# A change to a kernel

A Trainium2 kernel in raw Bass. Each change is traced through the code before it is run; then its result is given, and at the end why.

## The inputs

The reference program's inputs, by name, type and shape:

~~~text
x: float32 [6250, 128]
src: int32 [200000]
dst: int32 [200000]
edge_attr_16: float32 [200000, 16]
edge_weight: float32 [200000]
L0_gnn_w_q: float32 [128, 128]
L0_gnn_w_k: float32 [128, 128]
L0_gnn_w_v: float32 [128, 128]
L0_gnn_w_o: float32 [128, 128]
L0_gnn_b_o: float32 [128]
L1_gnn_W_rel: float32 [128, 128]
L1_gnn_b_rel: float32 [128]
L1_gnn_W_root: float32 [128, 128]
L2_gnn_W_self: float32 [2, 128, 128]
L2_gnn_b_self: float32 [2, 128]
L2_gnn_W_neigh: float32 [2, 128, 128]
L2_gnn_b_neigh: float32 [2, 128]
L2_gnn_layer_bias: float32 [2, 128]
L2_gnn_W_agg: float32 [128, 128]
L2_gnn_b_agg: float32 [128]
L3_gnn_W: float32 [4, 128, 32]
L3_gnn_a_l: float32 [4, 32, 1]
L3_gnn_a_r: float32 [4, 32, 1]
L3_gnn_bias: float32 [128]
~~~

## The kernel

This version passes the check below. Parts that the changes do not touch are left out, as marked.

~~~python
from contextlib import ExitStack
import concourse.bass as bass
from concourse import mybir
P = 128
N = 6250
E = 200000
D = 128
EDGE_ATTRS = 16
TILES = -(-E // P)
BLOCKS = -(-N // P)
GROUP = 7
GROUPS = BLOCKS // GROUP
RING = 16
HALF = RING // 2
STEPS = -(-(TILES + BLOCKS - 1) // RING) * RING
ITERS = STEPS // RING
CHUNKS = -(-(STEPS + RING) // P)
COLS = CHUNKS * P
AGG_W = 132
HEADS0, DH0 = 8, 16
HEADS3, DH3 = 4, 32
# ... lines 22 to 24 left out
ROW3 = HEADS3 * (DH3 + 2)
SPAN_ITERS = -(-E // (P * RING))
# ... lines 27 to 32 stand in the diff
RUN0 = [RING * i for i in ITER0]
EDGE0 = [P * RING * i for i in ITER0]
E_PAD = EDGE0[NC]
# ... lines 36 to 40 left out
QCOLS = 2 * P
assert max(QITERS) * QRING <= QCOLS and all(n % 4 == 0 for n in SPAN)
REC = HEADS3 + 1
PAD_DST = 20000.0
# ... lines 45 to 47 left out
AX = mybir.AxisListType.X
# ... lines 49 to 52 left out
(KV, QUERY, OUT0, ROOT, REL, SELF2A, NEIGH2A, SELF2B, NEIGH2B, AGG2, HEADS) = range(11)
PASSES = 11
def build(nc, x, src, dst, edge_attr, edge_weight, w, out, debug=None):
    ctx = ExitStack()
    with ctx:
        def sb(name, shape, dt=F32):
            return ctx.enter_context(nc.sbuf_tensor(name, shape, dt))
        def sem(name):
            return ctx.enter_context(nc.semaphore(name))
        def dram(name, shape, dt=F32):
# ... lines 63 to 66 left out
        head_table = dram("head_table", [BLOCKS * P, ROW3])
        right_table = dram("right_table", [BLOCKS * P, HEADS3])
# ... lines 69 to 72 left out
        X = sb("X", [P, BLOCKS, D])
        H = sb("H", [P, BLOCKS, D])
        scratch = sb("scratch", [P, BLOCKS * D + BLOCKS * AGG_W])
        R = scratch[:, 0:BLOCKS * D].rearrange("p (b f) -> p b f", f=D)
        AGG = scratch[:, BLOCKS * D:].rearrange("p (b f) -> p b f", f=AGG_W)
        step_table = sb("step_table", [P, 4, COLS])
        S_SRC, S_PLACE, S_W, S_W0 = range(4)
# ... lines 80 to 82 left out
        scaled = sb("scaled", [P, HALF, AGG_W])
        onehot = sb("onehot", [P, HALF, P])
# ... lines 85 to 90 stand in the diff
        ones = sb("ones", [P, P])
        epst = sb("epst", [P, 1])
        cnt = sb("cnt", [P, BLOCKS])
        inv_mean0 = sb("inv_mean0", [P, BLOCKS])
        inv_mean2 = sb("inv_mean2", [P, BLOCKS])
        W = {k: sb(f"w_{k}", [P, D]) for k in
             ("q", "k", "v", "o", "rel", "root", "self0", "self1", "neigh0", "neigh1", "agg", "heads", "left", "right")}
        bias = {k: sb(f"b_{k}", [P, D]) for k in
                ("o", "rel", "self0", "neigh0", "layer0", "self1", "neigh1", "layer1", "agg", "out")}
# ... lines 100 to 102 left out
        block_no = sb("block_no", [P, BLOCKS - 1])
        step_no = sb("step_no", [P, CHUNKS])
        cmp = sb("cmp", [P, (BLOCKS - 1) * CHUNKS])
# ... lines 106 to 111 left out
        tri = sb("tri", [P, P])
        before = sb("before", [P, 3, BLOCKS])
        first_edge = sb("first_edge", [P, BLOCKS], I32)
        w_lr = sb("w_lr", [P, 2 * HEADS3])
        right = sb("right", [P, BLOCKS, HEADS3])
        right0 = sb("right0", [P, NC, HEADS3])
        zeros = sb("zeros", [P, E_PAD // P * HEADS3 // 16])
# ... lines 119 to 126 left out
        block_start = sb("block_start", [P, BLOCKS - 1])
        quad_last_i = sb("quad_last_i", [P, NC], I32)
        quad_last = sb("quad_last", [P, NC])
        quad_count = sb("quad_count", [P, NC])
        quad_base = sb("quad_base", [P, NC])
        quad_b = sb("quad_b", [P, 2, NC])
        quad_t = sb("quad_t", [P, 2, NC])
        quad_over = sb("quad_over", [P, 2, NC])
        quad_i = sb("quad_i", [P, 2, 2, NC], I32)
        quad_row = sb("quad_row", [1, 2, NC * QCOLS], I32)
        quad_off = sb("quad_off", [P, NC, QCOLS])
        seam_i = sb("seam_i", [P, NC - 1], I32)
        seam = sb("seam", [P, 3, NC - 1])
        seam_b = sb("seam_b", [P, NC - 1], I32)
        seam_place = sb("seam_place", [P, NC - 1, P])
        quad_rec = sb("quad_rec", [P, QRING, 4 * REC])
        quad_place = sb("quad_place", [P, 2, 4])
        HT = scratch[:, 0:BLOCKS * ROW3].rearrange("p (b h f) -> p b h f", h=HEADS3, f=DH3 + 2)
# ... lines 145 to 161 left out
        run_src = piece(E_PAD // P + RING).bitcast(I32)
        run_dst = piece(E_PAD // P + 2 * NC).bitcast(I32)
        logw = piece(E_PAD // P)
        right_b = piece(SM * HEADS3)
        ps = [ctx.enter_context(nc.psum_tensor(f"ps{i}", [P, 1024], F32)) for i in range(4)]
# ... lines 167 to 170 left out
        consts = sem("consts")
# ... lines 172 to 183 left out
        step_table_ready = sem("step_table_ready")
# ... lines 185 to 192 stand in the diff
        lin_transposed = sem("lin_transposed")
        lin_turned = sem("lin_turned")
        lin_product = sem("lin_product")
        lin_used = sem("lin_used")
        idx_staged = sem("idx_staged")
        row_landed = [sem(f"row_landed{j}") for j in range(RING)]
# ... lines 199 to 201 left out
        block_added = sem("block_added")
        agg_cleared = sem("agg_cleared")
        agg_done = sem("agg_done")
        out_stored = sem("out_stored")
# ... lines 206 to 211 stand in the diff
        heads_stored = sem("heads_stored")
        right_stored = sem("right_stored")
        runs_padded = sem("runs_padded")
# ... lines 215 to 232 left out
        quads_loaded = sem("quads_loaded")
        quads_counted = sem("quads_counted")
        quads_summed = sem("quads_summed")
        quads_ready = sem("quads_ready")
        offsets_ready = sem("offsets_ready")
        offsets_spread = sem("offsets_spread")
# ... lines 239 to 245 left out
        quad_partial = sem("quad_partial")
# ... lines 247 to 253 stand in the diff
        tail = E - full_tiles * P
        def tiled(a, width):
# ... lines 256 to 262 left out
        LOGITS = H[:, 0:CHUNKS, :]
# ... lines 264 to 269 stand in the diff
            return bass.AP(tensor=a.tensor, offset=first, ap=[[step, n], [1, 1]])
# ... lines 271 to 273 left out
        def _(sp):
# ... lines 275 to 326 left out
            for layer in range(4):
                if layer == 2:
                    sp.wait_ge(quads_ready, 1)
                    for i in range(2):
                        for c in range(NC):
                            sp.dma_start(quad_d[i][:, c * QCOLS:(c + 1) * QCOLS].rearrange("a (k p) -> p (a k)", p=P),
                                         quad_i[:, i, :, c], allow_slow_non_contiguous=True).then_inc(quad_rows_stored, 16)
                    sp.wait_ge(quad_rows_stored, 16 * 2 * NC)
                    for i in range(2):
# ... lines 336 to 351 stand in the diff
                more = min(E, EDGE0[c + 1]) - EDGE0[c] - full * SPAN[c]
                for a_, t_, o_ in ((src, run_src, RUN0[c]), (dst, run_dst, RUN0[c] + 2 * c + 1), (edge_weight, logw, RUN0[c])):
# ... lines 354 to 361 left out
                             allow_slow_non_contiguous=True).then_inc(runs_loaded, 16)
# ... lines 363 to 368 stand in the diff
                sp.dma_start(right_b[:, 0:SPAN[c] * HEADS3],
# ... lines 370 to 403 left out
        def _(pool):
# ... lines 405 to 428 left out
            def gathers(layer, table):
                pool.wait_ge(table_stored, 16 * GROUPS * (layer + 1))
                with pool.Fori(0, ITERS) as k:
                    for j in range(RING):
                        if j % HALF == 0:
                            pool.wait_ge(idx_staged, k * 2 + (2 * (ITERS + 1) * layer + j // HALF + 1))
                            pool.wait_ge(row_scaled, k * RING + (STEPS * layer + j + HALF))
                            pool.sem_inc(round_open, 1)
                        pool.indirect_dma_start(out=rows[:, j, 0:D], out_offset=None, in_=table,
                                                in_offset=bass.IndirectOffsetOnAxis(ap=idx_stage[:, j:j + 1], axis=0))\
# ... lines 439 to 452 stand in the diff
                                        bounds_check=BLOCKS * P - 1, oob_is_err=False).then_inc(right0_loaded, 16)
            pool.wait_ge(heads_stored, 16 * GROUPS)
            def run_gathers(k):
                for j in range(RING):
                    if j % HALF == 0:
                        half = j // HALF
                        pool.wait_ge(idx_staged, k * 2 + (2 * (ITERS + 1) * 4 + half + 1))
# ... lines 460 to 468 left out
                run_gathers(k)
# ... lines 470 to 504 stand in the diff
                        by = 1.0 if weights is None else step_table[:, weights, bass.ds(k * RING + j, 1)]
                        act.activation(scaled[:, j % HALF, 0:D], rows[:, j, 0:D], ACT.Copy, scale=by)\
# ... lines 507 to 538 stand in the diff
            act.wait_ge(lin_used, GROUPS * PASSES + 1)
            def stage_run(n, half):
                n = n * RING + half * HALF
                act.copy(idx_stage[:, half * HALF:(half + 1) * HALF],
                         run_src[:, n:n + HALF] if isinstance(n, int) else run_src[:, bass.ds(n, HALF)]).then_inc(idx_staged, 1)
# ... lines 544 to 557 left out
            def exponentials(c):
                act.wait_ge(exponents_ready, c + 1)
                w4 = record[c % 2].rearrange("p (t r) -> p t r", r=REC)[:, 0:SPAN[c], 0:HEADS3]
                act.activation(w4, w4, ACT.Exp).then_inc(alphas_ready, 1)
# ... lines 562 to 567 stand in the diff
# ... lines 568 to 575 left out
        def _(pe):
# ... lines 577 to 582 left out
            for c in range(CHUNKS):
                pe.wait_ge(step_rows_ready, c + 1)
                if c >= 2:
                    pe.wait_ge(step_table_ready, c - 1)
                for k in range(4):
                    mm = pe.transpose(ps[c % 2][:, k * P:(k + 1) * P], GATHER_STEPS[:, c, k, :], ident[:, :])
# ... lines 589 to 652 stand in the diff
            for c in range(NC):
                pe.wait_ge(carries_ready, c + 1)
                for i in range(6):
                    mm = pe.transpose(ps[1 + i // 4][0:HEADS3, (i % 4) * P:(i % 4 + 1) * P], carry[:, i, :], ident[:, :])
                mm.then_inc(carries_turned, 1)
# ... lines 658 to 677 left out
        def _(dve):
            done = [0]
            class Chain:
                def __init__(self, per=0, g=None):
                    self.base, self.n, self.per, self.g = done[0], 0, per, g
                def then(self, ins):
                    ins.then_inc(ve, 1)
                    self.n += 1
                    if self.g is None:
                        done[0] += 1
                        dve.wait_ge(ve, self.base + self.n)
                    else:
                        dve.wait_ge(ve, self.g * self.per + (self.base + self.n))
                def close(self):
                    assert self.n == self.per
                    done[0] += self.per * GROUPS
            def bc(a, n):
                return a.rearrange("p (j a) -> p j a", a=1).to_broadcast([P, a.shape[-1], n])
            def flat(a):
                return a.rearrange("p j f -> p (j f)")
            def grp(t, g, w=D):
                return t[:, bass.ds(g * GROUP, GROUP), 0:w]
            def pg(i, w=D):
# ... lines 701 to 726 stand in the diff
                    for half in range(2):
# ... lines 728 to 740 stand in the diff
            dve.sem_inc(lin_used, 1)
# ... lines 742 to 806 left out
            dve.wait_ge(step_turned, CHUNKS)
# ... lines 808 to 822 stand in the diff
            c.then(dve.reciprocal(inv_mean0[:, :], inv_mean0[:, :]))
# ... lines 824 to 834 stand in the diff
                v = flat(grp(H, g)).rearrange("p (h d) -> p h d", d=DH0)
                c.then(dve.tensor_tensor(v, v, bc(sc, DH0), ALU.mult))
                dve.sem_inc(lin_used, 1)
            c.close()
            with dve.Fori(0, GROUPS) as g:
                c = Chain(1 + NORM_OPS, g)
                products(OUT0, g)
                c.then(dve.tensor_tensor(grp(X, g), grp(X, g), pg(1), ALU.add))
# ... lines 843 to 909 stand in the diff
                c.then(dve.tensor_tensor(cen, pg(1), grp(R, g), ALU.add))
                c.then(dve.scalar_tensor_tensor(out=grp(X, g), in0=cen, scalar=0.0, in1=grp(X, g), op0=ALU.max, op1=ALU.add))
                dve.sem_inc(lin_used, 1)
# ... lines 913 to 920 stand in the diff
                    dve.sem_inc(lin_used, 1)
# ... lines 922 to 928 stand in the diff
# ... lines 929 to 932 left out
                    dve.sem_inc(lin_used, 1)
# ... lines 934 to 944 stand in the diff
                products(AGG2, g)
                c.then(dve.tensor_tensor(grp(X, g), grp(X, g), pg(1), ALU.add))
                dve.sem_inc(lin_used, 1)
# ... lines 948 to 951 left out
            with dve.Fori(0, GROUPS) as g:
# ... lines 953 to 959 left out
                dve.sem_inc(heads_ready, 1)
                dve.sem_inc(lin_used, 1)
# ... lines 962 to 973 stand in the diff
# ... lines 974 to 976 left out
            dve.wait_ge(heads_stored, 16 * GROUPS)
# ... lines 978 to 1133 left out
~~~

## The check

Each version is built for the chip and then run in the instruction-level simulator with its race detector on. The run must end, and the outputs must be finite and agree with the reference within bounds. A version can fail by a data race, a semaphore race, a deadlock, NaN or inf, wrong values, a read of memory that it has not written, or a refusal by the build. The simulator fills memory that was never written with NaN and refuses most reads of bytes that still belong to an earlier tile.

## Change 1, to the kernel above

~~~diff
--- before.py
+++ after.py
@@ -27,6 +27,7 @@
 BIG = 1e38
 CHUNK_ITERS = (30, 28, 24, SPAN_ITERS - 82)
 NC = len(CHUNK_ITERS)
+AT_STARTS, AT_QUADS = 40, 60
 SPLIT = 6
 SPAN = [RING * i for i in CHUNK_ITERS]
 ITER0 = [sum(CHUNK_ITERS[:c]) for c in range(NC + 1)]
@@ -85,6 +86,8 @@
         work = sb("work", [P, 4, GROUP * D])
         stage, turned, cen, sq = (work[:, i, :].rearrange("p (j f) -> p j f", f=D) for i in range(4))
         small = sb("small", [P, 8, GROUP * HEADS0])
+        stats = sb("stats", [P, GROUP, 6])
+        moments = sb("moments", [P, GROUP, 2])
         iota = sb("iota", [P, P])
         pidx = sb("pidx", [P, 1])
         ident = sb("ident", [P, P])
@@ -185,8 +188,11 @@
         blocks_stored = sem("blocks_stored")
         blocks_loaded = sem("blocks_loaded")
         ve = sem("ve")
+        norm_stats = sem("norm_stats")
         norm_sum = sem("norm_sum")
         norm_root = sem("norm_root")
+        norm_scaled = sem("norm_scaled")
+        normed = sem("normed")
         table_ready = sem("table_ready")
         table_stored = sem("table_stored")
         lin_staged = sem("lin_staged")
@@ -206,6 +212,7 @@
         out_ready = sem("out_ready")
         zeroed = sem("zeroed")
         right_cleared = sem("right_cleared")
+        cnt_ready = sem("cnt_ready")
         starts_summed = sem("starts_summed")
         starts_ready = sem("starts_ready")
         heads_ready = sem("heads_ready")
@@ -247,7 +254,7 @@
         quad_added = sem("quad_added")
         quad_placed = sem("quad_placed")
         quad_scaled = sem("quad_scaled")
-        SCALED0, PARTIAL0, ADDED0 = RING, HALF, 4
+        SCALED0, PARTIAL0, ADDED0 = RING, HALF, 2
         full_tiles = E // P
         fullc = full_tiles // P
         rest = full_tiles - fullc * P
@@ -264,6 +271,9 @@
         ATTR = [(slice(3 * i, 3 * i + 3), (i % 2) * 3 * EAW) for i in range(4)] + [(slice(12, 13), 0)]
         GATHER_STEPS = scratch[:, 0:CHUNKS * 4 * P].rearrange("p (c k e) -> p c k e", k=4, e=P)
         diag = work[:, 2:4, :].rearrange("p i f -> p (i f)")[:, 0:2 * NC * P].rearrange("p (i m) -> p i m", m=P)
+        def step_sum(j, width):
+            at = j % 2 * 512
+            return ps[3][:, at:at + width]
         def grp_of(t, g):
             return t[:, bass.ds(g * GROUP, GROUP), :]
         def every(a, first, step, n):
@@ -336,16 +346,12 @@
                         sp.dma_start(quad_row[:, i, :], quad_d[i]).then_inc(quad_row_loaded, 16)
                 rows_d = tables[layer].rearrange("(g j p) f -> g p j f", p=P, j=GROUP)
                 with sp.Fori(0, GROUPS) as g:
-                    sp.wait_ge(table_ready, g + (GROUPS * layer + 1))
+                    if layer < 3:
+                        sp.wait_ge(normed, g + (GROUPS * layer + 2))
+                    else:
+                        sp.wait_ge(table_ready, g + 1)
                     sp.dma_start(rows_d[bass.ds(g, 1), :, :, :].rearrange("a p j f -> (a p) j f"),
                                  H[:, bass.ds(g * GROUP, GROUP), :]).then_inc(table_stored, 16)
-            heads_d = head_table.rearrange("(g j p) f -> g p j f", p=P, j=GROUP)
-            with sp.Fori(0, GROUPS) as g:
-                sp.wait_ge(heads_ready, g + 1)
-                sp.dma_start(heads_d[bass.ds(g, 1), :, :, :].rearrange("a p j f -> (a p) j f"),
-                             HT[:, bass.ds(g * GROUP, GROUP), :, :].rearrange("p j h f -> p j (h f)")).then_inc(heads_stored, 16)
-            sp.wait_ge(heads_ready, GROUPS)
-            sp.dma_start(right_table.rearrange("(b p) h -> p b h", p=P), right[:, :, :]).then_inc(right_stored, 16)
             sp.wait_ge(runs_padded, 1)
             for c in range(NC):
                 full = min(P, (E - EDGE0[c]) // SPAN[c])
@@ -363,6 +369,13 @@
                 n = min(P, (E - 1 - EDGE0[c]) // SPAN[c])
                 sp.dma_start(run_dst[0:n, o_ + SPAN[c] + 1:o_ + SPAN[c] + 2], every(dst, EDGE0[c] + SPAN[c], SPAN[c], n),
                              allow_slow_non_contiguous=True).then_inc(runs_loaded, 16)
+            heads_d = head_table.rearrange("(g j p) f -> g p j f", p=P, j=GROUP)
+            with sp.Fori(0, GROUPS) as g:
+                sp.wait_ge(heads_ready, g + 1)
+                sp.dma_start(heads_d[bass.ds(g, 1), :, :, :].rearrange("a p j f -> (a p) j f"),
+                             HT[:, bass.ds(g * GROUP, GROUP), :, :].rearrange("p j h f -> p j (h f)")).then_inc(heads_stored, 16)
+            sp.wait_ge(heads_ready, GROUPS)
+            sp.dma_start(right_table.rearrange("(b p) h -> p b h", p=P), right[:, :, :]).then_inc(right_stored, 16)
             sp.wait_ge(right_scattered, 16 * BLOCKS)
             sp.wait_ge(quad_row_loaded, 32)
             def load_right(c):
@@ -439,14 +452,16 @@
                             .then_inc(row_landed[j], 16)
             for layer in range(4):
                 gathers(layer, tables[layer])
-            pool.wait_ge(right_stored, 16)
             pool.wait_ge(right_cleared, 16)
             pool.wait_ge(starts_ready, 1)
             for b in range(BLOCKS):
+                if b % GROUP == 0:
+                    pool.wait_ge(heads_ready, b // GROUP + 1)
                 pool.indirect_dma_start(out=right_edges, out_offset=bass.IndirectOffsetOnAxis(ap=first_edge[:, b:b + 1], axis=0),
                                         in_=right[:, b, :], in_offset=None, bounds_check=E_PAD - 1, oob_is_err=False)\
                     .then_inc(right_scattered, 16)
             pool.wait_ge(dst0_ready, 1)
+            pool.wait_ge(right_stored, 16)
             for c in range(NC):
                 pool.indirect_dma_start(out=right0[:, c, :], out_offset=None, in_=right_table,
                                         in_offset=bass.IndirectOffsetOnAxis(ap=dst0[:, c:c + 1], axis=0),
@@ -470,35 +485,52 @@
         @block.scalar
         def _(act):
             act.sem_inc(row_scaled, SCALED0)
-            for s in (lin_staged, lin_turned):
+            for s in (lin_staged, lin_turned, normed):
                 act.sem_inc(s, 1)
-            def root(g, n):
+            def norm(g, n):
                 act.wait_ge(norm_sum, g + (GROUPS * n + 1))
-                act.activation(small[:, 3, 0:GROUP], small[:, 2, 0:GROUP], ACT.Sqrt, bias=epst[:, 0:1],
-                               scale=1.0 / D).then_inc(norm_root, 1)
-            def turn(p, source, ready, base, roots=None):
-                with act.Fori(0, GROUPS) as g:
-                    act.wait_ge(ready, g + (base + 1))
-                    act.wait_ge(lin_transposed, g + (GROUPS * p + 1))
-                    act.copy(stage, source[:, bass.ds(g * GROUP, GROUP), 0:D]).then_inc(lin_staged, 1)
-                    act.wait_ge(lin_transposed, g + (GROUPS * p + 2))
-                    act.wait_ge(lin_product, g + (GROUPS * p + 1))
-                    act.copy(turned.rearrange("p j f -> p (j f)"), ps[0][:, 0:GROUP * D]).then_inc(lin_turned, 1)
-                    if roots is not None:
-                        root(g, roots)
-            def turn_agg(p, layers, roots=None):
+                act.activation(small[:, 3, 0:GROUP], moments[:, :, 1], ACT.Sqrt, bias=epst[:, 0:1]).then_inc(norm_root, 1)
+                act.wait_ge(norm_scaled, g + (GROUPS * n + 1))
+                for j in range(GROUP):
+                    b = bass.ds(g * GROUP + j, 1)
+                    ins = act.activation(H[:, b, :].rearrange("p a f -> p (a f)"), X[:, b, :].rearrange("p a f -> p (a f)"),
+                                         ACT.Relu, bias=small[:, 5, j:j + 1], scale=small[:, 4, j:j + 1])
+                ins.then_inc(normed, 1)
+            def turn_group(g, p, source, ready, base):
+                act.wait_ge(ready, g + (base + 1))
+                act.wait_ge(lin_transposed, g + (GROUPS * p + 1))
+                at = g * GROUP
+                src_ = source[:, at:at + GROUP, 0:D] if isinstance(g, int) else source[:, bass.ds(at, GROUP), 0:D]
+                act.copy(stage, src_).then_inc(lin_staged, 1)
+                act.wait_ge(lin_transposed, g + (GROUPS * p + 2))
+                act.wait_ge(lin_product, g + (GROUPS * p + 1))
+                act.copy(turned.rearrange("p j f -> p (j f)"), ps[0][:, 0:GROUP * D]).then_inc(lin_turned, 1)
+            def turn(p, source, ready, base, n=None):
+                if n is None:
+                    with act.Fori(0, GROUPS) as g:
+                        turn_group(g, p, source, ready, base)
+                    return
+                turn_group(0, p, source, ready, base)
+                with act.Fori(0, GROUPS - 1) as g:
+                    turn_group(g + 1, p, source, ready, base)
+                    norm(g, n)
+                with act.Fori(GROUPS - 1, GROUPS) as g:
+                    norm(g, n)
+            def turn_agg(p, layers, n=None):
                 act.wait_ge(agg_done, layers)
-                turn(p, AGG, lin_used, GROUPS * p, roots)
+                turn(p, AGG, lin_used, GROUPS * p, n)
             def stage_indices(layer, k, half):
                 act.copy(idx_stage[:, half * HALF:(half + 1) * HALF],
                          step_table[:, S_SRC, bass.ds(k * RING + half * HALF, HALF)] if not isinstance(k, int)
                          else step_table[:, S_SRC, k * RING + half * HALF:k * RING + (half + 1) * HALF])\
                     .then_inc(idx_staged, 1)
-            def scale(layer, weights):
-                act.wait_ge(step_table_ready, CHUNKS)
-                stage_indices(layer, 0, 0)
-                stage_indices(layer, 0, 1)
-                with act.Fori(0, ITERS) as k:
+            def first_indices(layer):
+                if layer:
+                    act.wait_ge(idx_staged, 2 * (ITERS + 1) * layer)
+                for half in range(2):
+                    stage_indices(layer, 0, half)
+            def scale(layer, weights, p, ready, base):
+                def body(k):
                     for j in range(RING):
                         act.wait_ge(row_landed[j], k * 16 + (16 * (ITERS * layer + 1)))
                         act.wait_ge(partial_ready, k * RING + (STEPS * layer + j + 1))
@@ -507,32 +539,37 @@
                             .then_inc(row_scaled, 1)
                         if j % HALF == HALF - 1:
                             stage_indices(layer, k + 1, j // HALF)
+                with act.Fori(0, GROUPS) as k:
+                    body(k)
+                    turn_group(k, p, H, ready, base)
+                with act.Fori(GROUPS, ITERS) as k:
+                    body(k)
             act.wait_ge(logits_ready, 5)
             act.activation(TR[:, :, 3, :], LOGITS, ACT.Sigmoid).then_inc(sigmoid_ready, 1)
             act.wait_ge(sigmoid_ready, 1)
             act.sem_inc(tile_rows_ready, 1)
             with act.Fori(0, GROUPS) as g:
-                root(g, 0)
+                norm(g, 0)
             act.wait_ge(tile_rows_stored, 16)
             for c in range(CHUNKS):
                 act.wait_ge(step_turned, c + 1)
                 act.copy(step_table[:, :, c * P:(c + 1) * P],
                          ps[c % 2][:, 0:4 * P].rearrange("p (k s) -> p k s", k=4)).then_inc(step_table_ready, 1)
-            turn(KV, H, table_ready, 0)
-            scale(0, S_W0)
+            first_indices(0)
+            scale(0, S_W0, KV, normed, 1)
+            first_indices(1)
             turn_agg(QUERY, 1)
-            turn(OUT0, H, lin_used, GROUPS * QUERY + 1, roots=1)
-            turn(ROOT, H, table_ready, GROUPS)
-            scale(1, None)
-            turn_agg(REL, 2, roots=2)
-            turn(SELF2A, H, table_ready, 2 * GROUPS)
-            scale(2, S_W)
+            turn(OUT0, H, lin_used, GROUPS * QUERY + 1, n=1)
+            scale(1, None, ROOT, normed, GROUPS + 1)
+            first_indices(2)
+            turn_agg(REL, 2, n=2)
+            scale(2, S_W, SELF2A, normed, 2 * GROUPS + 1)
+            first_indices(3)
             turn_agg(NEIGH2A, 3)
-            turn(SELF2B, H, table_ready, 3 * GROUPS)
-            scale(3, S_W)
+            scale(3, S_W, SELF2B, lin_used, GROUPS * NEIGH2A + 1)
             turn_agg(NEIGH2B, 4)
-            turn(AGG2, H, lin_used, GROUPS * (NEIGH2B) + 1, roots=3)
-            turn(HEADS, H, table_ready, 4 * GROUPS)
+            turn(AGG2, H, lin_used, GROUPS * NEIGH2B + 1, n=3)
+            turn(HEADS, H, normed, 3 * GROUPS + 1)
             act.wait_ge(runs_loaded, 16 * RUN_LOADS)
             act.wait_ge(logw_ready, 1)
             act.activation(logw, logw, ACT.Ln).then_inc(logw_ready, 1)
@@ -562,6 +599,7 @@
                 if c > 0:
                     act.wait_ge(shift_placed, c)
                     act.activation(factor[:, :], ps[3][:, 512:512 + HEADS3], ACT.Exp).then_inc(factor_ready, 1)
+            act.wait_ge(idx_staged, 2 * (ITERS + 1) * 4)
             stage_run(0, 0)
             stage_run(0, 1)
             take_rows(0, 0, CHUNK_ITERS[0])
@@ -589,64 +627,69 @@
                 mm.then_inc(step_turned, 1)
             pe.wait_ge(loaded_w, 16 * WLOADS)
             pe.wait_ge(step_table_ready, CHUNKS)
+            def linear_group(g, p, weights):
+                pe.wait_ge(lin_staged, g + (GROUPS * p + 2))
+                pe.wait_ge(lin_turned, g + (GROUPS * p + 1))
+                for j in range(GROUP):
+                    mm = pe.transpose(ps[0][:, j * D:(j + 1) * D], stage[:, j, :], ident[:, :])
+                mm.then_inc(lin_transposed, 1)
+                pe.wait_ge(lin_turned, g + (GROUPS * p + 2))
+                pe.wait_ge(lin_used, g + (GROUPS * p + 1))
+                for j in range(GROUP):
+                    for i, m in enumerate(weights):
+                        n = m.shape[-1]
+                        mm = pe.matmul(ps[1 + i][:, j * n:(j + 1) * n], turned[:, j, :], m[:, :], start=True, stop=True)
+                mm.then_inc(lin_product, 1)
             def linear(p, weights):
                 with pe.Fori(0, GROUPS) as g:
-                    pe.wait_ge(lin_staged, g + (GROUPS * p + 2))
-                    pe.wait_ge(lin_turned, g + (GROUPS * p + 1))
-                    for j in range(GROUP):
-                        mm = pe.transpose(ps[0][:, j * D:(j + 1) * D], stage[:, j, :], ident[:, :])
-                    mm.then_inc(lin_transposed, 1)
-                    pe.wait_ge(lin_turned, g + (GROUPS * p + 2))
-                    pe.wait_ge(lin_used, g + (GROUPS * p + 1))
-                    for j in range(GROUP):
-                        for i, m in enumerate(weights):
-                            n = m.shape[-1]
-                            mm = pe.matmul(ps[1 + i][:, j * n:(j + 1) * n], turned[:, j, :], m[:, :], start=True, stop=True)
-                    mm.then_inc(lin_product, 1)
-            def partials(layer, width):
-                with pe.Fori(0, ITERS) as k:
+                    linear_group(g, p, weights)
+            def partials(layer, width, p, weights, extras=()):
+                def body(k):
                     for j in range(RING):
                         n = k * RING + (STEPS * layer + j + 1)
                         pe.wait_ge(onehot_ready, n)
                         pe.wait_ge(row_scaled, n + SCALED0)
                         pe.wait_ge(block_added, n)
-                        pe.matmul(ps[j % 4][:, 0:width], onehot[:, j % HALF, :], scaled[:, j % HALF, 0:width],
+                        pe.matmul(step_sum(j, width), onehot[:, j % HALF, :], scaled[:, j % HALF, 0:width],
                                   start=True, stop=True).then_inc(partial_ready, 1)
-            linear(KV, [W["k"], W["v"]])
-            pe.wait_ge(lin_used, GROUPS * (KV + 1) + 1)
-            partials(0, D + 1)
+                with pe.Fori(0, GROUPS) as k:
+                    body(k)
+                    linear_group(k, p, weights)
+                at = GROUPS
+                for stop, extra in (*extras, (ITERS, None)):
+                    with pe.Fori(at, stop) as k:
+                        body(k)
+                    if extra:
+                        extra()
+                    at = stop
+            def starts():
+                pe.wait_ge(cnt_ready, 1)
+                pe.matmul(ps[1][:, 0:BLOCKS], tri[:, :], cnt[:, :], start=True, stop=True)
+                pe.matmul(ps[2][:, 0:BLOCKS], ones[:, :], cnt[:, :], start=True, stop=True).then_inc(starts_summed, 1)
+            def quads():
+                pe.wait_ge(quads_counted, 1)
+                pe.matmul(ps[1][:, 0:NC * (BLOCKS - 1)], ones[:, :], cmp[:, 0:NC * (BLOCKS - 1)], start=True, stop=True)\
+                    .then_inc(quads_summed, 1)
+                pe.wait_ge(offsets_ready, 1)
+                for i in range(2 * NC):
+                    mm = pe.matmul(ps[2][:, i * P:(i + 1) * P], ones[:, :], diag[:, i, :], start=True, stop=True)
+                mm.then_inc(offsets_spread, 1)
+            partials(0, D + 1, KV, [W["k"], W["v"]])
             pe.wait_ge(agg_done, 1)
             linear(QUERY, [W["q"]])
             linear(OUT0, [W["o"]])
-            linear(ROOT, [W["root"]])
-            pe.wait_ge(consts, 10)
-            pe.matmul(ps[3][:, 0:BLOCKS], tri[:, :], cnt[:, :], start=True, stop=True)
-            pe.matmul(ps[3][:, 512:512 + BLOCKS], ones[:, :], cnt[:, :], start=True, stop=True).then_inc(starts_summed, 1)
-            pe.wait_ge(starts_ready, 1)
-            pe.wait_ge(quads_counted, 1)
-            pe.matmul(ps[3][:, 0:NC * (BLOCKS - 1)], ones[:, :], cmp[:, 0:NC * (BLOCKS - 1)], start=True, stop=True)\
-                .then_inc(quads_summed, 1)
-            pe.wait_ge(offsets_ready, 1)
-            for i in range(2 * NC):
-                mm = pe.matmul(ps[3][:, i * P:(i + 1) * P], ones[:, :], diag[:, i, :], start=True, stop=True)
-            mm.then_inc(offsets_spread, 1)
+            partials(1, D, ROOT, [W["root"]], [(AT_STARTS, starts), (AT_QUADS, quads)])
+            pe.wait_ge(agg_done, 2)
             pe.wait_ge(offsets_spread, 2)
-            pe.wait_ge(lin_used, GROUPS * (ROOT + 1) + 1)
-            partials(1, D)
-            pe.wait_ge(agg_done, 2)
             linear(REL, [W["rel"]])
-            linear(SELF2A, [W["neigh0"], W["self0"]])
-            pe.wait_ge(lin_used, GROUPS * (SELF2A + 1) + 1)
-            partials(2, D)
+            partials(2, D, SELF2A, [W["neigh0"], W["self0"]])
             pe.wait_ge(agg_done, 3)
             linear(NEIGH2A, [W["neigh0"]])
-            linear(SELF2B, [W["neigh1"], W["self1"]])
-            pe.wait_ge(lin_used, GROUPS * (SELF2B + 1) + 1)
-            partials(3, D)
+            partials(3, D, SELF2B, [W["neigh1"], W["self1"]])
             pe.wait_ge(agg_done, 4)
             linear(NEIGH2B, [W["neigh1"]])
             linear(AGG2, [W["agg"]])
-            pe.wait_ge(starts_ready, 2)
+            pe.wait_ge(starts_ready, 1)
             linear(HEADS, [W["heads"], w_lr])
             pe.wait_ge(lin_used, GROUPS * PASSES + 1)
             pe.sem_inc(quad_partial, QRING)
@@ -701,26 +744,24 @@
                 return ps[i][:, 0:GROUP * w].rearrange("p (j f) -> p j f", f=w)
             def rowbc(t):
                 return t.rearrange("p (a f) -> p a f", a=1).to_broadcast([P, GROUP, D])
-            NORM_OPS = 7
+            NORM_OPS = 4
             def norm(c, g, n):
-                s = small
-                c.then(dve.tensor_reduce(s[:, 0, 0:GROUP], grp(X, g), AX, ALU.add))
-                c.then(dve.tensor_scalar(s[:, 1, 0:GROUP], s[:, 0, 0:GROUP], 1.0 / D, None, ALU.mult))
-                c.then(dve.tensor_tensor(cen, grp(X, g), bc(s[:, 1, 0:GROUP], D), ALU.subtract))
-                c.then(dve.tensor_tensor(flat(sq), flat(cen), flat(cen), ALU.mult))
-                c.then(dve.tensor_reduce(s[:, 2, 0:GROUP], sq, AX, ALU.add))
+                for j in range(GROUP):
+                    ins = dve.bn_stats(stats[:, j, :], X[:, bass.ds(g * GROUP + j, 1), :].rearrange("p a f -> p (a f)"))
+                c.then(ins)
+                dve.sem_inc(norm_stats, 1)
+                for j in range(GROUP):
+                    ins = dve.bn_aggr(moments[:, j, :], stats[:, j, :])
+                c.then(ins)
                 dve.sem_inc(norm_sum, 1)
                 dve.wait_ge(norm_root, g + (GROUPS * n + 1))
-                c.then(dve.reciprocal(s[:, 4, 0:GROUP], s[:, 3, 0:GROUP]))
-                c.then(dve.scalar_tensor_tensor(out=grp(H, g), in0=cen, scalar=0.0, in1=bc(s[:, 4, 0:GROUP], D),
-                                                op0=ALU.max, op1=ALU.mult))
-                dve.sem_inc(table_ready, 1)
-            def sums(layer, width, place):
-                dve.memset(AGG[:, :, :].rearrange("p b f -> p (b f)"), 0.0).then_inc(agg_cleared, 1)
-                dve.wait_ge(agg_cleared, layer + 1)
-                dve.wait_ge(step_table_ready, CHUNKS)
-                dve.wait_ge(blocks_loaded, 16)
-                with dve.Fori(0, ITERS) as k:
+                dve.wait_ge(normed, g + (GROUPS * n + 1))
+                c.then(dve.reciprocal(small[:, 4, 0:GROUP], small[:, 3, 0:GROUP]))
+                c.then(dve.scalar_tensor_tensor(out=small[:, 5, 0:GROUP], in0=moments[:, :, 0], scalar=-1.0,
+                                                in1=small[:, 4, 0:GROUP], op0=ALU.mult, op1=ALU.mult))
+                dve.sem_inc(norm_scaled, 1)
+            def sums(layer, width, other, extras=()):
+                def body(k):
                     _, at = nc.values_load_multi_w_load_instructions(
                         step_block[0:1, bass.ds(k * RING, RING)], engines=DVE_ONLY, min_val=0, max_val=BLOCKS - 1,
                         skip_runtime_bounds_check_because="a step's block is below BLOCKS by construction")
@@ -728,13 +769,30 @@
                         for j in range(half * HALF, (half + 1) * HALF):
                             dve.wait_ge(partial_ready, k * RING + (STEPS * layer + j + 1))
                             dve.tensor_scalar(onehot[:, j % HALF, :], iota[:, :],
-                                              place[:, bass.ds(k * RING + j, 1)], None, ALU.is_equal)\
+                                              step_table[:, S_PLACE, bass.ds(k * RING + j, 1)], None, ALU.is_equal)\
                                 .then_inc(onehot_ready, 1)
                         for j in range(half * HALF, (half + 1) * HALF):
                             dve.wait_ge(partial_ready, k * RING + (STEPS * layer + j + 1 + PARTIAL0))
                             dve.wait_ge(block_added, k * RING + (STEPS * layer + j + ADDED0))
                             s = AGG[:, bass.ds(at[j], 1), 0:width].rearrange("p a f -> p (a f)")
-                            dve.tensor_tensor(s, s, ps[j % 4][:, 0:width], ALU.add).then_inc(block_added, 1)
+                            dve.tensor_tensor(s, s, step_sum(j, width), ALU.add).then_inc(block_added, 1)
+                dve.memset(AGG[:, :, :].rearrange("p b f -> p (b f)"), 0.0).then_inc(agg_cleared, 1)
+                dve.wait_ge(agg_cleared, layer + 1)
+                dve.wait_ge(step_table_ready, CHUNKS)
+                dve.wait_ge(blocks_loaded, 16)
+                per, group = other
+                with dve.Fori(0, GROUPS) as k:
+                    body(k)
+                    c = Chain(per, k)
+                    group(c, k)
+                c.close()
+                at = GROUPS
+                for stop, extra in (*extras, (ITERS, None)):
+                    with dve.Fori(at, stop) as k:
+                        body(k)
+                    if extra:
+                        extra()
+                    at = stop
                 dve.wait_ge(block_added, STEPS * (layer + 1) + ADDED0)
                 dve.sem_inc(agg_done, 1)
             dve.sem_inc(block_added, ADDED0)
@@ -808,15 +866,13 @@
             dve.wait_ge(table_stored, 16 * GROUPS)
             def products(p, g):
                 dve.wait_ge(lin_product, g + (GROUPS * p + 2))
-            with dve.Fori(0, GROUPS) as g:
-                c = Chain(3, g)
+            def keys_values(c, g):
                 products(KV, g)
                 c.then(dve.tensor_copy(grp(R, g), pg(1)))
                 c.then(dve.tensor_copy(grp(H, g), pg(2)))
                 dve.sem_inc(lin_used, 1)
                 c.then(dve.tensor_tensor(grp(X, g), grp(X, g), rowbc(bias["o"][:, :]), ALU.add))
-            c.close()
-            sums(0, D + 1, step_table[:, S_PLACE, :])
+            sums(0, D + 1, (3, keys_values))
             c = Chain()
             c.then(dve.tensor_copy(cnt[:, :], AGG[:, :, D]))
             c.then(dve.tensor_scalar(inv_mean0[:, :], cnt[:, :], 1.0, None, ALU.max))
@@ -824,11 +880,12 @@
             c.then(dve.tensor_scalar(inv_mean0[:, :], inv_mean0[:, :], SCALE0, None, ALU.mult))
             c.then(dve.tensor_scalar(inv_mean2[:, :], cnt[:, :], 1.0, None, ALU.add))
             c.then(dve.reciprocal(inv_mean2[:, :], inv_mean2[:, :]))
+            dve.sem_inc(cnt_ready, 1)
             with dve.Fori(0, GROUPS) as g:
                 c = Chain(4, g)
                 products(QUERY, g)
                 c.then(dve.tensor_tensor(cen, pg(1), grp(R, g), ALU.mult))
-                sc = small[:, 5, 0:GROUP * HEADS0]
+                sc = small[:, 6, 0:GROUP * HEADS0]
                 c.then(dve.tensor_reduce(sc, flat(cen).rearrange("p (h d) -> p h d", d=DH0), AX, ALU.add))
                 c.then(dve.tensor_tensor(sc.rearrange("p (j h) -> p j h", h=HEADS0), sc.rearrange("p (j h) -> p j h", h=HEADS0),
                                          bc(inv_mean0[:, bass.ds(g * GROUP, GROUP)], HEADS0), ALU.mult))
@@ -843,67 +900,67 @@
                 dve.sem_inc(lin_used, 1)
                 norm(c, g, 1)
             c.close()
-            with dve.Fori(0, GROUPS) as g:
-                c = Chain(1, g)
+            def root_terms(c, g):
                 products(ROOT, g)
                 c.then(dve.tensor_tensor(grp(R, g), pg(1), rowbc(bias["rel"][:, :]), ALU.add))
                 dve.sem_inc(lin_used, 1)
-            c.close()
-            dve.wait_ge(starts_summed, 1)
-            c = Chain()
-            c.then(dve.tensor_copy(before[:, 0, :], ps[3][:, 512:512 + BLOCKS]))
-            c.then(dve.tensor_tensor_scan(before[:, 1, :], before[:, 0, :], zeros[:, 0:BLOCKS], 0.0, ALU.add, ALU.add))
-            c.then(dve.tensor_tensor(before[:, 1, :], before[:, 1, :], before[:, 0, :], ALU.subtract))
-            c.then(dve.tensor_tensor(before[:, 1, :], before[:, 1, :], ps[3][:, 0:BLOCKS], ALU.add))
-            c.then(dve.tensor_scalar(before[:, 2, :], cnt[:, :], 0.0, float(2 * E_PAD), ALU.is_equal, ALU.mult))
-            c.then(dve.tensor_tensor(first_edge[:, :], before[:, 1, :], before[:, 2, :], ALU.add))
-            dve.sem_inc(starts_ready, 1)
-            for i, k_ in enumerate(("left", "right")):
-                c.then(dve.tensor_tensor(W[k_][:, :], W[k_][:, :], W["heads"][:, :], ALU.mult))
-                c.then(dve.tensor_reduce(w_lr[:, i * HEADS3:(i + 1) * HEADS3], W[k_][:, :].rearrange("p (h o) -> p h o", o=DH3),
-                                         AX, ALU.add))
-            dve.sem_inc(starts_ready, 1)
-            NB = BLOCKS - 1
-            dve.wait_ge(quads_loaded, 16 * (2 * NC - 1))
-            c.then(dve.tensor_copy(quad_last[:, :], quad_last_i[:, :]))
-            quad_cmp = cmp[:, 0:NC * NB].rearrange("p (c b) -> p c b", c=NC)
-            quad_cmp2 = cmp[:, NC * NB:2 * NC * NB].rearrange("p (c b) -> p c b", c=NC)
-            c.then(dve.tensor_tensor(quad_cmp, quad_last[:, :].rearrange("p (c a) -> p c a", a=1).to_broadcast([P, NC, NB]),
-                                     block_start[:, :].rearrange("p (a b) -> p a b", a=1).to_broadcast([P, NC, NB]), ALU.is_lt))
-            dve.sem_inc(quads_counted, 1)
-            dve.wait_ge(quads_summed, 1)
-            c.then(dve.tensor_tensor(quad_cmp2, ps[3][:, 0:NC * NB].rearrange("p (c b) -> p c b", c=NC),
-                                     block_no[:, :].rearrange("p (a b) -> p a b", a=1).to_broadcast([P, NC, NB]), ALU.add))
-            for i in range(2):
-                c.then(dve.tensor_scalar(quad_cmp, quad_cmp2, step_no[:, i:i + 1], None, ALU.is_le))
-                c.then(dve.tensor_reduce(quad_b[:, i, :], quad_cmp, AX, ALU.add))
-                c.then(dve.tensor_scalar(quad_t[:, i, :], quad_b[:, i, :], -1.0, step_no[:, i:i + 1], ALU.mult, ALU.add))
-                c.then(dve.tensor_tensor(quad_over[:, i, :], quad_t[:, i, :], quad_count[:, :], ALU.is_gt))
-                c.then(dve.tensor_tensor(quad_t[:, i, :], quad_t[:, i, :], quad_count[:, :], ALU.min))
-                c.then(dve.tensor_tensor(quad_i[:, 1, i, :], quad_t[:, i, :], quad_base[:, :], ALU.add))
-                c.then(dve.tensor_copy(quad_i[:, 0, i, :], quad_b[:, i, :]))
-            dve.sem_inc(quads_ready, 1)
-            c.then(dve.tensor_scalar(quad_over[:, :, :], quad_over[:, :, :], 2 * PAD_DST, None, ALU.mult))
-            c.then(dve.scalar_tensor_tensor(out=quad_over[:, :, :], in0=quad_b[:, :, :], scalar=float(P), in1=quad_over[:, :, :],
-                                            op0=ALU.mult, op1=ALU.add))
-            for i in range(2 * NC):
-                c.then(dve.tensor_scalar(diag[:, i, :], ident[:, :], quad_over[:, i % 2, i // 2:i // 2 + 1], None, ALU.mult))
-            dve.sem_inc(offsets_ready, 1)
-            dve.wait_ge(offsets_spread, 1)
-            c.then(dve.tensor_copy(quad_off[:, :, :].rearrange("p c s -> p (c s)"), ps[3][:, :]))
-            dve.sem_inc(offsets_spread, 1)
-            c.then(dve.tensor_copy(seam[:, 0, :], seam_i[:, :]))
-            ns = NC - 1
-            seam_cmp = cmp[:, 0:ns * NB].rearrange("p (c b) -> p c b", c=ns)
-            c.then(dve.tensor_tensor(seam_cmp, block_start[:, :].rearrange("p (a b) -> p a b", a=1).to_broadcast([P, ns, NB]),
-                                     seam[:, 0, :].rearrange("p (c a) -> p c a", a=1).to_broadcast([P, ns, NB]), ALU.is_le))
-            c.then(dve.tensor_reduce(seam[:, 1, :], seam_cmp, AX, ALU.add))
-            c.then(dve.tensor_copy(seam_b[:, :], seam[:, 1, :]))
-            c.then(dve.scalar_tensor_tensor(out=seam[:, 2, :], in0=seam[:, 1, :], scalar=-float(P), in1=seam[:, 0, :],
-                                            op0=ALU.mult, op1=ALU.add))
-            for i in range(ns):
-                c.then(dve.tensor_scalar(seam_place[:, i, :], iota[:, :], seam[:, 2, i:i + 1], None, ALU.is_equal))
-            sums(1, D, step_table[:, S_PLACE, :])
+            def starts():
+                dve.wait_ge(starts_summed, 1)
+                c = Chain()
+                c.then(dve.tensor_copy(before[:, 0, :], ps[2][:, 0:BLOCKS]))
+                c.then(dve.tensor_tensor_scan(before[:, 1, :], before[:, 0, :], zeros[:, 0:BLOCKS], 0.0, ALU.add, ALU.add))
+                c.then(dve.tensor_tensor(before[:, 1, :], before[:, 1, :], before[:, 0, :], ALU.subtract))
+                c.then(dve.tensor_tensor(before[:, 1, :], before[:, 1, :], ps[1][:, 0:BLOCKS], ALU.add))
+                c.then(dve.tensor_scalar(before[:, 2, :], cnt[:, :], 0.0, float(2 * E_PAD), ALU.is_equal, ALU.mult))
+                c.then(dve.tensor_tensor(first_edge[:, :], before[:, 1, :], before[:, 2, :], ALU.add))
+                for i, k_ in enumerate(("left", "right")):
+                    c.then(dve.tensor_tensor(W[k_][:, :], W[k_][:, :], W["heads"][:, :], ALU.mult))
+                    c.then(dve.tensor_reduce(w_lr[:, i * HEADS3:(i + 1) * HEADS3], W[k_][:, :].rearrange("p (h o) -> p h o", o=DH3),
+                                             AX, ALU.add))
+                dve.sem_inc(starts_ready, 1)
+            def quads():
+                NB = BLOCKS - 1
+                c = Chain()
+                dve.wait_ge(quads_loaded, 16 * (2 * NC - 1))
+                c.then(dve.tensor_copy(quad_last[:, :], quad_last_i[:, :]))
+                quad_cmp = cmp[:, 0:NC * NB].rearrange("p (c b) -> p c b", c=NC)
+                quad_cmp2 = cmp[:, NC * NB:2 * NC * NB].rearrange("p (c b) -> p c b", c=NC)
+                c.then(dve.tensor_tensor(quad_cmp, quad_last[:, :].rearrange("p (c a) -> p c a", a=1).to_broadcast([P, NC, NB]),
+                                         block_start[:, :].rearrange("p (a b) -> p a b", a=1).to_broadcast([P, NC, NB]), ALU.is_lt))
+                dve.sem_inc(quads_counted, 1)
+                dve.wait_ge(quads_summed, 1)
+                c.then(dve.tensor_tensor(quad_cmp2, ps[1][:, 0:NC * NB].rearrange("p (c b) -> p c b", c=NC),
+                                         block_no[:, :].rearrange("p (a b) -> p a b", a=1).to_broadcast([P, NC, NB]), ALU.add))
+                for i in range(2):
+                    c.then(dve.tensor_scalar(quad_cmp, quad_cmp2, step_no[:, i:i + 1], None, ALU.is_le))
+                    c.then(dve.tensor_reduce(quad_b[:, i, :], quad_cmp, AX, ALU.add))
+                    c.then(dve.tensor_scalar(quad_t[:, i, :], quad_b[:, i, :], -1.0, step_no[:, i:i + 1], ALU.mult, ALU.add))
+                    c.then(dve.tensor_tensor(quad_over[:, i, :], quad_t[:, i, :], quad_count[:, :], ALU.is_gt))
+                    c.then(dve.tensor_tensor(quad_t[:, i, :], quad_t[:, i, :], quad_count[:, :], ALU.min))
+                    c.then(dve.tensor_tensor(quad_i[:, 1, i, :], quad_t[:, i, :], quad_base[:, :], ALU.add))
+                    c.then(dve.tensor_copy(quad_i[:, 0, i, :], quad_b[:, i, :]))
+                dve.sem_inc(quads_ready, 1)
+                c.then(dve.tensor_scalar(quad_over[:, :, :], quad_over[:, :, :], 2 * PAD_DST, None, ALU.mult))
+                c.then(dve.scalar_tensor_tensor(out=quad_over[:, :, :], in0=quad_b[:, :, :], scalar=float(P), in1=quad_over[:, :, :],
+                                                op0=ALU.mult, op1=ALU.add))
+                for i in range(2 * NC):
+                    c.then(dve.tensor_scalar(diag[:, i, :], ident[:, :], quad_over[:, i % 2, i // 2:i // 2 + 1], None, ALU.mult))
+                dve.sem_inc(offsets_ready, 1)
+                dve.wait_ge(offsets_spread, 1)
+                c.then(dve.tensor_copy(quad_off[:, :, :].rearrange("p c s -> p (c s)"), ps[2][:, :]))
+                dve.sem_inc(offsets_spread, 1)
+                c.then(dve.tensor_copy(seam[:, 0, :], seam_i[:, :]))
+                ns = NC - 1
+                seam_cmp = cmp[:, 0:ns * NB].rearrange("p (c b) -> p c b", c=ns)
+                c.then(dve.tensor_tensor(seam_cmp, block_start[:, :].rearrange("p (a b) -> p a b", a=1).to_broadcast([P, ns, NB]),
+                                         seam[:, 0, :].rearrange("p (c a) -> p c a", a=1).to_broadcast([P, ns, NB]), ALU.is_le))
+                c.then(dve.tensor_reduce(seam[:, 1, :], seam_cmp, AX, ALU.add))
+                c.then(dve.tensor_copy(seam_b[:, :], seam[:, 1, :]))
+                c.then(dve.scalar_tensor_tensor(out=seam[:, 2, :], in0=seam[:, 1, :], scalar=-float(P), in1=seam[:, 0, :],
+                                                op0=ALU.mult, op1=ALU.add))
+                for i in range(ns):
+                    c.then(dve.tensor_scalar(seam_place[:, i, :], iota[:, :], seam[:, 2, i:i + 1], None, ALU.is_equal))
+            sums(1, D, (1, root_terms), [(AT_STARTS, starts), (AT_QUADS, quads)])
             with dve.Fori(0, GROUPS) as g:
                 c = Chain(2 + NORM_OPS, g)
                 products(REL, g)
@@ -913,8 +970,7 @@
                 norm(c, g, 2)
             c.close()
             def self_terms(p, i, with_bias):
-                with dve.Fori(0, GROUPS) as g:
-                    c = Chain(3 + with_bias, g)
+                def group(c, g):
                     products(p, g)
                     c.then(dve.tensor_tensor(cen, pg(1), bc(inv_mean2[:, bass.ds(g * GROUP, GROUP)], D), ALU.mult))
                     c.then(dve.tensor_tensor(cen, cen, pg(2), ALU.add))
@@ -922,7 +978,7 @@
                     c.then(dve.tensor_tensor(grp(R, g), cen, rowbc(bsum[:, i, :]), ALU.add))
                     if with_bias:
                         c.then(dve.tensor_tensor(grp(X, g), grp(X, g), rowbc(bias["agg"][:, :]), ALU.add))
-                c.close()
+                return 3 + with_bias, group
             def neighbours(p, table):
                 with dve.Fori(0, GROUPS) as g:
                     c = Chain(3, g)
@@ -934,11 +990,15 @@
                     if table:
                         dve.sem_inc(table_ready, 1)
                 c.close()
-            self_terms(SELF2A, 0, 1)
-            sums(2, D, step_table[:, S_PLACE, :])
+            sums(2, D, self_terms(SELF2A, 0, 1))
             neighbours(NEIGH2A, True)
-            self_terms(SELF2B, 1, 0)
-            sums(3, D, step_table[:, S_PLACE, :])
+            sums(3, D, self_terms(SELF2B, 1, 0))
+            c = Chain()
+            c.then(dve.memset(run_src, 0))
+            c.then(dve.memset(run_dst, int(PAD_DST)))
+            c.then(dve.memset(run_dst[:, 0:1], -1))
+            c.then(dve.memset(logw, 1.0))
+            dve.sem_inc(runs_padded, 1)
             neighbours(NEIGH2B, False)
             with dve.Fori(0, GROUPS) as g:
                 c = Chain(1 + NORM_OPS, g)
@@ -962,12 +1022,7 @@
                 c.then(dve.tensor_tensor(grp(X, g), grp(X, g), rowbc(bias["out"][:, :]), ALU.add))
             c.close()
             c = Chain()
-            c.then(dve.memset(run_src, 0))
-            c.then(dve.memset(run_dst, int(PAD_DST)))
-            c.then(dve.memset(run_dst[:, 0:1], -1))
-            c.then(dve.memset(logw, 1.0))
             c.then(dve.memset(right0[:, :, :], 0.0))
-            dve.sem_inc(runs_padded, 1)
             dve.wait_ge(runs_loaded, 16 * RUN_LOADS)
             for i in range(NC):
                 c.then(dve.tensor_copy(dst0[:, i:i + 1], run_dst[:, RUN0[i] + 2 * i + 1:RUN0[i] + 2 * i + 2]))
~~~

### Trace

1. Hunks in order.
 - Constants `AT_STARTS, AT_QUADS = 40, 60`.
 - Buffers `stats` [P,7,6] and `moments` [P,7,2].
 - Semaphores `norm_stats`, `norm_scaled`, `normed`, `cnt_ready`.
 - `ADDED0` 4 to 2. `step_sum` puts the step products in the two banks of `ps[3]`.
 - sync: table stores wait on `normed` for layers 0 to 2. The run loads move ahead of the `head_table` stores.
 - gpsimd: the `right` scatters wait on `heads_ready` per group, and `right_stored` is waited for later.
 - scalar: `norm` writes H; `turn_group`; `first_indices` is split off; the first seven trips of each `scale` also carry a linear group. A wait on `idx_staged` precedes `stage_run`.
 - tensor: `linear_group` goes inside `partials`; `starts` and `quads` run at trips 40 and 60 on `ps[1]` and `ps[2]`; `consts` and `lin_used` waits go.
 - vector: `bn_stats`/`bn_aggr`; `sums` carries `group` and extras; `sc` moves to `small[:, 6]`; the memsets of `run_src`, `run_dst`, `logw` and the `runs_padded` increment move to just after `sums(3, ...)`.

2. Sizes. TILES = 1563, BLOCKS = 49, GROUPS = 7. STEPS = 1616, ITERS = 101, CHUNKS = 13, COLS = 1664. SPAN_ITERS = 98, so E_PAD = 200704 and E_PAD // P = 1568.

3. Two-slot PSUM ring. PE step m waits `block_added >= m+1`, and the semaphore starts at 2, so adds 0..m-2 are complete. Slot m%2 was last read by add m-2. At m=0 and 1 the initial 2 suffices; at m=2 add 0 is required. PE then writes one bank while DVE can read only the other. Eight one-hots precede the adds, and PE advances two steps before it needs add 0, which DVE reaches. At the end `STEPS*(layer+1)+2` matches. This closes.

4. Interleaving. In trip k, ACT runs body(k), then `turn_group(k)`; PE runs body(k), then `linear_group(k)`; DVE runs body(k), then `group`. None needs trip k+1 of another. `linear_group` uses `ps[0]` to `ps[2]`, disjoint from `ps[3]`. After seven trips each loop covers 7..40, 40..60, 60..101 for layer 1, the same bounds on PE and DVE, while ACT's 7..101 has no extra. No cycle appears.

5. `norm`. The chain has four `then` calls: stats, aggregate, reciprocal, negated mean. NORM_OPS = 4 agrees. Width 128, population variance, `Sqrt(var + eps)`, then Relu(x*r - mean*r): the same value as before. DVE overwrites `small[:, 4]` and `small[:, 5]` only after `normed >= g+7n+1`; with the initial 1, that means the earlier ACT groups finished. `small[:, 3]` and `moments` close through `norm_root` and `norm_sum`. `stats` is rewritten only after the aggregate's `ve` wait.

6. Counts of `normed`. The group g of norm n finishes at 7n+g+2. The sync wait `g + (GROUPS*layer + 2)`, and the bases 1, 8, 15 and 22 in `turn_group`, which add 1, all give that. `table_ready` is now incremented only by `neighbours(NEIGH2A)`, and the layer 3 store waits for `g + 1`. Equal.

7. ACT with `n`: turn(0), then turn(g+1), norm(g). For REL, turn(g+1) waits on `lin_used` of group g. DVE increments `lin_used` before its `norm`, so it does not wait for ACT first. Last trip: turn(6), norm(5), norm(6). Closed. H group g is copied to `stage` before norm(g) writes it, with `lin_transposed` between.

8. `first_indices(0)` lost the wait `step_table_ready >= CHUNKS`. Can ACT read columns 0..15 of its own copy early? The last `step_turned >= 13` implies that PE passed `step_table_ready >= 11`, so chunk 0 had landed. Later columns follow from `partial_ready` above its initial credit, which PE gives after `step_table_ready >= CHUNKS`. Closed.

9. `idx_stage` between layers: the unused indices of trip 101 are overwritten by `first_indices`, guarded by `act.wait_ge(idx_staged, 2*(ITERS+1)*layer)`. Gathers of trip 100 had landed. The same guard stands before `stage_run`.

10. `starts` and `quads`. PE at trip 40 follows adds made after the last ROOT group, so `ps[1]` is free. `quads_counted` comes after DVE's reads in `starts`. Eight diagonals fill 1024 columns of `ps[2]`. `offsets_spread` 2 guards REL. The removed `consts` wait stood before the matmuls that read `tri` and `ones`, whose writers are left out; nothing printed decides it.

11. The moved memsets. Which bytes are `run_src`, `run_dst` and `logw`? `piece` is left out. The widths are 1568+16 = 1584, 1568+8 = 1576, 1568, and `right_b` is 480*4 = 1920: together 6648. `step_table` has 4*1664 = 6656 words per partition, a fit within 8 words; X and H have only 6272, and scratch beyond HT has 12740-6664 = 6076. The new place, directly after the last step sum, also suits a reuse of `step_table`. Placement in H or AGG would be worse, because `NEIGH2B` still uses both.

12. Are all readers of `step_table` done at that point? DVE has waited for `block_added` of all of layer 3, hence for all matmuls, hence for `row_scaled` of the last activation. ACT in trip 100, j = 15, issues `act.activation(...).then_inc(row_scaled, 1)` and only then `stage_indices(3, 101, 1)`, which reads `step_table[:, S_SRC, 1624:1632]` and increments `idx_staged`. No DVE line printed between that and the memsets waits on `idx_staged` or anything ACT does later. The chain PE to DVE leaves the activation, not the copy.

13. Overlap: with pieces from word 0, `run_dst` covers 1584..3159, which holds 1624..1631. The `run_dst` memset is thus unordered with the ACT read. Formerly it came after `HEADS`, whose `lin_product` depended on later ACT work; the move lost that chain. The half 0 copy at j = 7 precedes later activations in strict FIFO, so it is ordered.

14. Other moves: `right` scatters start after `heads_ready`; `right0` is cleared before `dst0_ready`; `AGG` is cleared after `step_turned >= 13`. These hold.

15. Ranking. The only open fault is the last index copy against the `run_dst` memset, resting on the inferred home of the pieces. Values would probably survive since the copied indices are unused, so the forecast is a report of unordered accesses rather than wrong numbers.

Verdict before the run: it fails with a data race (chance of passing: 36 in 100).

### Result

The version failed with a data race.

~~~text
RaceCondition: Single-core race (core 0)
WRITE(step_table) without proper synchronization with prior op READ(step_table) which is Activation instruction #7574, but this WRITE is only synchronized with Activation instructions through #7573.
Prior Instruction I-3339 : ACT TensorCopy out=[dt.int32@idx_stage_set+8:[[16, 128], [1, 8]]] in=[dt.float32@step_table_set:R[Activation_tmp_3344][[6656, 128], [1, 8]]]  update:S[idx_staged]++1
Current Instruction I-10967 : DVE Memset wait:S[ve]>=328 out=[dt.int32@step_table_set+1584:[[6656, 128], [1, 1576]]] mode=Const constant=20000  update:S[ve]++1
~~~

## Trying a fix

Steps 12 and 13 found this: ACT #7574 is the final `stage_indices` copy, and the memset at `step_table_set+1584` is `run_dst`; its wait `S[ve]>=328` orders DVE alone. DVE must first wait for all 816 layer increments of `idx_staged`.

~~~diff
--- before.py
+++ after.py
@@ -995,4 +995,5 @@
             sums(3, D, self_terms(SELF2B, 1, 0))
             c = Chain()
+            dve.wait_ge(idx_staged, 2 * (ITERS + 1) * 4)
             c.then(dve.memset(run_src, 0))
             c.then(dve.memset(run_dst, int(PAD_DST)))
~~~

Each layer gives 2 increments in `first_indices` and 202 in `scale`, so 816 includes the reported copy. ACT reaches it without anything DVE does later, so no deadlock follows. The next increments, in `stage_run`, come after `runs_loaded`, which needs `runs_padded`, and so after the new wait. The remaining risk is a second fault in the many other moves, such as the dropped `consts` wait or left-out users of the run buffers; passing is more likely than not. Chance of passing: 77 in 100.

The patched version passed the check.

The run bears out the cause, and no second fault showed; the patched version was not run on a chip. The wait cures the fault: 816 counts the reported copy. It gives up only the freedom of DVE to start the memsets during that copy; the early place of the memsets stays. By the printed widths `run_src` ends at word 1583, so directly before the `run_dst` memset would also do.

## Why change 1 failed

A write needs an order after the prior read of the same words; the message and the code give this rule. Before the change the memsets stood after the HEADS loop, whose `lin_product` needed later ACT work.

On a chip the two may truly be unordered, but by the code the copied words feed no gather: trip 101 does not exist, and `stage_run(0, 1)` overwrites that half after its own `idx_staged` wait. Values would not change (not run).

The trace in hindsight. The verdict before the run was right, and steps 12 and 13 decided it. Words 1624 to 1631 come from the code, since the message gives the start of the read only as a register. One reason in step 8 is too wide: the copy `stage_indices(0, 1, 0)` at j = 7 of trip 0 reads columns 16 to 23 after `partial_ready >= 8`, which the initial credit of 8 (`PARTIAL0 = HALF`) likely already meets; the line that gives it is left out. Those columns lie in chunk 0, so the step's argument for chunk 0 covers them and its conclusion stands. Step 11 inferred the home of the pieces from sizes, since `piece` is left out; the message settles this for `run_dst`. The `tri` doubt of step 10 is not named by the message; the patched version leaves the `consts` wait out as well and passed, so no race was reported there.

To carry over. When a clear of reused memory moves earlier, find the last instruction of each engine that reads the old contents, prefetches past the final trip included, and check that the clear is ordered after it. The increment that the clear waits for may come from that instruction itself or from work ordered after it, as `lin_product` did before the change; an increment from an instruction before it is not enough.
